# A change to a kernel

A Trainium2 kernel in Tile for eight cores. Each change is traced through the code before it is run; then its result is given, and at the end why.

## The inputs

From the reference program:

~~~python
kernel_name = 'mk_prb_d1_jaxref_r8_3ebd5c'
~~~

The reference program's inputs, by name, type and shape, before any split over the cores:

~~~text
L0_attn_hidden_states: bfloat16 [16, 512, 128]
L0_attn_Wq: bfloat16 [128, 128]
L0_attn_bq: bfloat16 [128]
L0_attn_Wk: bfloat16 [128, 128]
L0_attn_bk: bfloat16 [128]
L0_attn_Wv: bfloat16 [128, 128]
L0_attn_bv: bfloat16 [128]
L0_attn_Wo: bfloat16 [128, 128]
L0_attn_bo: bfloat16 [128]
L0_attn_rel_k: bfloat16 [41, 8]
L0_attn_rel_v: bfloat16 [41, 8]
L0_ffn_g1: bfloat16 [128]
L0_ffn_g2: bfloat16 [128]
L0_ffn_Wq: bfloat16 [128, 128]
L0_ffn_Wkc: bfloat16 [32, 128]
L0_ffn_Wvc: bfloat16 [32, 128]
L0_ffn_Wo: bfloat16 [128, 128]
L0_ffn_Wr: bfloat16 [8, 128]
L0_ffn_expert_bias: bfloat16 [8]
L0_ffn_sW1: bfloat16 [128, 128]
L0_ffn_sW2: bfloat16 [128, 128]
L0_ffn_sW3: bfloat16 [128, 128]
L0_ffn_eW1: bfloat16 [8, 128, 128]
L0_ffn_eW2: bfloat16 [8, 128, 128]
L0_ffn_eW3: bfloat16 [8, 128, 128]
~~~

## The kernel

This version passes the check below. Parts that the changes do not touch are left out, as marked.

~~~python
import numpy as np
import ml_dtypes
import concourse.tile as tile
import concourse.bass as bass
from concourse import mybir
F32 = mybir.dt.float32
F32R = mybir.dt.float32r
BF = mybir.dt.bfloat16
AF = mybir.ActivationFunctionType
OP = mybir.AluOpType
AX = mybir.AxisListType
BIG = 1e30
def input_shard_spec():
    return {"L0_attn_hidden_states": (("core_a", "core_b", "hbm"), None, None)}
def _consts():
# ... lines 16 to 43 left out
    mbd = np.zeros((4, 4, 8, 32)); seli = np.zeros((4, 4, 8, 4, 32))
    for j in range(4):
        mbd[:, j, :, 3 - j::4] = 1
    for i in range(4):
        for d in range(8):
            seli[i, :, d, i, d] = 1
    c["mbd"] = mbd.reshape(128, 32); c["seli"] = seli.reshape(128, 128)
    return c
def kernel(tc, ins, outs):
    nc = tc.nc
    V, A, G, T = nc.vector, nc.scalar, nc.gpsimd, nc.tensor
    def full(t):
        return t[tuple(slice(None) for _ in t.shape)]
# ... lines 57 to 60 left out
    names = ["ident", "sel", "mr0", "ind", "ohk", "ohv", "mbd", "seli"]
# ... lines 62 to 66 left out
    from contextlib import ExitStack
    RT32 = float(np.sqrt(32.0))
    with ExitStack() as es:
        P1 = es.enter_context(tc.sbuf_pool(name="p1", bufs=1))
        PA = es.enter_context(tc.sbuf_pool(name="pa", bufs=2))
        DP = es.enter_context(tc.tile_pool(name="dp", bufs=1, space=bass.MemoryType.DRAM))
        cur = {}
        def ring(shape, dt=F32, name="S"):
            return cur["ps"].tile(shape, dt, name=name, tag="S", bufs=cur["nS"])
        def misc(shape, dt=F32, name="M"):
            return cur["ps"].tile(shape, dt, name=name, tag="M", bufs=cur["nM"])
        def avb(shape, name):
            return cur["ps"].tile(shape, F32, name=name, tag="AV", bufs=1)
        def mm(out, lhsT, rhs, start, stop=True, **k):
            T.matmul(out, lhsT=lhsT, rhs=rhs, start=start, stop=stop, skip_group_check=True, **k)
# ... lines 82 to 88 stand in the diff
        ID, IDF, MQ = C["ident"], CF[:, 0:128], CF[:, 128:640]
        def load(ap, shape, name, eng=nc.sync):
            t = P1.tile(shape, BF, name=name)
            eng.dma_start(out=t[:], in_=ap)
            return t
        nc.scalar.dma_start(out=CF[:], in_=cf_d[:, :])
        nc.scalar.dma_start(out=CB[:], in_=cb_d[:, :])
        fWq = load(F_("Wq"), [128, 128], "fWq")
        fWkc = load(F_("Wkc"), [32, 128], "fWkc")
        g12 = P1.tile([128, 2], BF, name="g12")
        nc.sync.dma_start(out=g12[:, 0:1], in_=F_("g1").unsqueeze(1))
        fWvc = load(F_("Wvc"), [32, 128], "fWvc")
        fWo = load(F_("Wo"), [128, 128], "fWo")
        aWq = load(A_("Wq"), [128, 128], "aWq")
        aWk = load(A_("Wk"), [128, 128], "aWk")
# ... lines 104 to 109 left out
        nc.sync.dma_start(out=cols[:, 0:1], in_=A_("bq").unsqueeze(1))
        nc.sync.dma_start(out=cols[:, 1:2], in_=A_("bk").unsqueeze(1))
        rk41 = load(rk, [41, 8], "rk41")
        rv41 = load(rv, [41, 8], "rv41")
        bvb = P1.tile([128, 128], BF, name="bvb")
        nc.sync.dma_start(out=bvb[:], in_=A_("bv").partition_broadcast(128))
        rvb = P1.tile([128, 2, 8], BF, name="rvb")
        nc.sync.dma_start(out=rvb[:], in_=bass.AP(rvt, 0, [[0, 128], [320, 2], [1, 8]]))
        aWo = load(A_("Wo"), [128, 128], "aWo")
        bob = P1.tile([128, 128], BF, name="bob")
        nc.sync.dma_start(out=bob[:], in_=A_("bo").partition_broadcast(128))
        nc.sync.dma_start(out=g12[:, 1:2], in_=F_("g2").unsqueeze(1))
        fWr = load(F_("Wr"), [8, 128], "fWr")
        ebb = P1.tile([128, 8], BF, name="ebb")
        nc.sync.dma_start(out=ebb[:], in_=F_("expert_bias").partition_broadcast(128))
        Wn = {}
        for n in ("1", "3", "2"):
            t = P1.tile([128, 9, 128], BF, name="Wn" + n)
# ... lines 128 to 134 stand in the diff
        A.activation(out=wup[:], in_=neg[:, 0:1], func=AF.Exp)
# ... lines 136 to 143 stand in the diff
            V.tensor_copy(out=VF[:, 1, :, 32 * s:32 * s + 32],
# ... lines 145 to 153 stand in the diff
        nmr = P1.tile([128, 8], F32, name="nmr")
        xnb = P1.tile([128, 8, 128], BF, name="xnb", tag="xnb")
        nx = P1.tile([128, 8, 128], F32, name="nx")
        g12f = P1.tile([128, 2], F32, name="g12f")
        V.tensor_copy(out=g12f[:, 0:1], in_=g12[:, 0:1])
        nh = P1.tile([128, 1024], BF, name="nh")
        nl = P1.tile([128, 1024], BF, name="nl")
        xnT = P1.tile([128, 1024], BF, name="xnT")
        for b in range(2):
            sl, cl = slice(4 * b, 4 * b + 4), slice(512 * b, 512 * b + 512)
            for t in range(4 * b, 4 * b + 4):
                V.bn_stats(out=st[:, t, :], in_=X[:, t, :])
            for t in range(4 * b, 4 * b + 4):
                V.bn_aggr(out=mv[:, t, :], in_=st[:, t, :])
            V.tensor_scalar(out=vv[:, b, 0, :], in0=mv[:, sl, 1], scalar1=1e-5, scalar2=None, op0=OP.add)
            V.tensor_scalar(out=vv[:, b, 1, :], in0=mv[:, sl, 1], scalar1=1.0 + 1e-6, scalar2=1e-11, op0=OP.mult, op1=OP.add)
            vf = vv[:, b].rearrange("p a b -> p (a b)")
            pw0 = G.tensor_tensor(out=vf, in0=vf, in1=neg[:, 0:8], op=OP.pow)
            V.scalar_tensor_tensor(out=nmr[:, sl], in0=mv[:, sl, 0], scalar=-1.0, in1=vv[:, b, 0, :], op0=OP.mult, op1=OP.mult)
            ptr = misc([128, 4, 128])
            for t in range(4):
                V.tensor_scalar(out=nx[:, 4 * b + t, :], in0=X[:, 4 * b + t, :], scalar1=mv[:, 4 * b + t, 0:1],
                                scalar2=vv[:, b, 1, t:t + 1], op0=OP.subtract, op1=OP.mult)
                T.transpose(ptr[:, t, :], nx[:, 4 * b + t, :], IDF)
            A.activation(out=nh[:, cl], in_=ptr[:].rearrange("p a b -> p (a b)"), func=AF.Identity, scale=g12f[:, 0:1])
            V.scalar_tensor_tensor(out=nl[:, cl], in0=ptr[:].rearrange("p a b -> p (a b)"), scalar=g12f[:, 0:1], in1=nh[:, cl],
                                   op0=OP.mult, op1=OP.subtract)
        ptw = misc([128, 8, 128], BF)
# ... lines 182 to 207 stand in the diff
        WvT = P1.tile([128, 128], BF, name="WvT")
        WoT = P1.tile([128, 128], BF, name="WoT")
        SELQ = P1.tile([128, 512], BF, name="SELQ")
        D = P1.tile([128, 1], F32, name="D")
        bqk = P1.tile([128, 8], F32, name="bqk")
        WqTx = P1.tile([128, 512], BF, name="WqTx")
        WkTx = P1.tile([128, 512], BF, name="WkTx")
        Qn = P1.tile([128, 2, 4, 512], BF, name="Qn")
        Kn = P1.tile([128, 2, 4, 512], BF, name="Kn")
        MT = P1.tile([128, 128 * 8], BF, name="MT")
        MR = P1.tile([128, 160], BF, name="MR")
        ML = P1.tile([128, 160], BF, name="ML")
        Va = P1.tile([128, 16, 17, 16], BF, name="Va")
        BV = P1.tile([128, 2, 16, 8], F32, name="BV")
        xn = P1.tile([128, 8, 128], F32, name="xn", tag="xn")
        RS = {}
        def late_memsets():
            with tc.issue_after(pw0.ins):
                late_memsets_()
        def late_memsets_():
            G.memset(rkrep[:], 0.0)
            G.memset(TB[:], 0.0)
            G.memset(Va[:], 0.0)
            G.memset(Va[:, :, 0:16, 8:9], 1.0)
            for i in range(2):
                G.memset(rwt[i][:], 0.0)
            for i in range(NRS):
                G.memset(rst[i][:], 0.0)
            for t in range(8):
                G.tensor_scalar(out=xn[:, t, :], in0=X[:, t, :], scalar1=mv[:, t, 0:1], scalar2=vv[:, t // 4, 0, t % 4:t % 4 + 1],
                                op0=OP.subtract, op1=OP.mult)
        def xnt(b):
            ptb = misc([128, 4, 128], BF)
            for t in range(4 * b, 4 * b + 4):
                A.activation(out=xnb[:, t, :], in_=X[:, t, :], func=AF.Identity, scale=vv[:, b, 0, t % 4:t % 4 + 1], bias=nmr[:, t:t + 1])
                T.transpose(ptb[:, t % 4, :], xnb[:, t, :], ID)
            A.copy(out=xnT[:, 512 * b:512 * b + 512], in_=ptb[:].rearrange("p a b -> p (a b)"))
        def selw():
            cf = P1.tile([128, 2], F32, name="cf_")
            V.tensor_copy(out=cf[:], in_=cols[:, 2:4])
            V.tensor_tensor(out=D[:], in0=cf[:, 0:1], in1=cf[:, 1:2], op=OP.subtract)
            V.scalar_tensor_tensor(out=SELQ[:], in0=C["mr0"], scalar=D[:], in1=C["sel"], op0=OP.mult, op1=OP.add)
            pwk = misc([128, 512])
            mm(pwk[:], aWk[:], C["sel"], True)
            A.copy(out=WkTx[:], in_=pwk[:])
            pwq = misc([128, 512])
            mm(pwq[:], aWq[:], SELQ[:], True)
            A.copy(out=WqTx[:], in_=pwq[:])
        def selb():
            pb = misc([128, 16])
            for hg in range(4):
                mm(pb[:, hg:hg + 1], SELQ[:, hg * 128:hg * 128 + 128], cols[:, 0:1], hg == 0)
            for hg in range(4):
                mm(pb[:, 4 + hg:5 + hg], C["sel"][:, hg * 128:hg * 128 + 128], cols[:, 1:2], False, False)
                mm(pb[:, 4 + hg:5 + hg], C["sel"][:, hg * 128:hg * 128 + 128], cols[:, 3:4], False)
            V.tensor_copy(out=bqk[:], in_=pb[:, 0:8])
        def qk(b, hg, k):
            pq = misc([128, 512])
            mm(pq[:], (WkTx if k else WqTx)[:, hg * 128:hg * 128 + 128], xnT[:, b * 512:b * 512 + 512], True)
            if k:
                V.scalar_tensor_tensor(out=Kn[:, b, hg, :], in0=pq[:], scalar=bqk[:, 4 + hg:5 + hg], in1=C["ind"], op0=OP.add, op1=OP.add)
            else:
                V.scalar_tensor_tensor(out=Qn[:, b, hg, :], in0=pq[:], scalar=bqk[:, hg:hg + 1], in1=MQ, op0=OP.add, op1=OP.mult)
        def reltabs():
            V.tensor_copy(out=rkrep[:, :, 0:8], in_=rk41[:].unsqueeze(1).to_broadcast([41, 4, 8]))
            pt_ = misc([128, 70])
            mm(pt_[:], rkrep[:].rearrange("p a b -> p (a b)"), C["ohk"][0:41, :], True)
            for g in range(4):
                V.tensor_copy(out=TB[32 * g:32 * g + 32, g, :], in_=pt_[32 * g:32 * g + 32, :])
            pf_ = misc([128, 4, 8])
            for m in range(4):
                mm(pf_[:, m, :], C["ohv"][0:41, m * 128:m * 128 + 128], rv41[:], m == 0)
            ft = P1.tile([128, 4, 8], BF, name="ft")
            V.tensor_copy(out=ft[:], in_=pf_[:])
            fd = DP.tile([512, 8], BF, name="fd")
            nc.sync.dma_start(out=fd[:].rearrange("(m p) d -> p m d", p=128), in_=ft[:])
            fdt = fd[:].tensor
            nc.sync.dma_start(out=MT[:], in_=bass.AP(fdt, 0, [[8, 128], [1, 1024]]))
            nc.sync.dma_start(out=MR[:], in_=bass.AP(fdt, 128 * 8, [[8, 128], [1, 160]]))
            nc.sync.dma_start(out=ML[:], in_=bass.AP(fdt, 275 * 8, [[8, 128], [1, 160]]))
        def wts1():
            p_ = misc([128, 4, 128], BF)
            T.transpose(p_[:, 0, :], aWv[:], ID)
            T.transpose(p_[:, 1, :], fWo[:], ID)
            T.transpose(p_[:, 2, :], aWo[:], ID)
            T.transpose(p_[:, 3, 0:8], fWr[:], ID[0:8, 0:8])
            V.tensor_copy(out=WvT[:], in_=p_[:, 0, :])
            V.tensor_copy(out=WofT[:], in_=p_[:, 1, :])
            V.tensor_copy(out=WoT[:], in_=p_[:, 2, :])
            V.tensor_copy(out=WrT[:], in_=p_[:, 3, 0:8])
            for v in range(2):
                V.tensor_tensor(out=BV[:, v], in0=bvb[:].rearrange("p (h d) -> p h d", d=8),
                                in1=rvb[:, v, :].unsqueeze(1).to_broadcast([128, 16, 8]), op=OP.add)
        def vals(b):
            pvv = misc([128, 4, 128])
            for t in range(4):
                mm(pvv[:, t, :], xnT[:, (4 * b + t) * 128:(4 * b + t) * 128 + 128], WvT[:], t == 0)
# ... lines 305 to 331 stand in the diff
            def __call__(self):
                self.k += 1
                upto = len(self.items) * self.k // self.n
# ... lines 335 to 341 stand in the diff
                po = avb([128, 512], "po")
                for kt in range(4):
# ... lines 344 to 360 stand in the diff
        lg = P1.tile([128, 8, 8], F32, name="lg")
# ... lines 362 to 370 stand in the diff
                                       accum_out=ss[:, 0, t:t + 1])
            sl = slice(4 * b, 4 * b + 4)
            V.tensor_scalar(out=ss[:, 1, sl], in0=ss[:, 0, sl], scalar1=1 / 128.0, scalar2=1e-6, op0=OP.mult, op1=OP.add)
            G.tensor_tensor(out=ss[:, 1, sl], in0=ss[:, 1, sl], in1=neg[:, 0:4], op=OP.pow)
            if b == 0:
                V.tensor_copy(out=g12f[:, 1:2], in_=g12[:, 1:2])
            for t in range(4 * b, 4 * b + 4):
                G.tensor_scalar(out=nx[:, t, :], in0=X2[:, t, :], scalar1=ss[:, 1, t:t + 1], scalar2=None, op0=OP.mult)
        def res2(b):
            cl = slice(512 * b, 512 * b + 512)
            pt2 = misc([128, 4, 128])
            for t in range(4):
                T.transpose(pt2[:, t, :], nx[:, 4 * b + t, :], IDF)
            p2 = pt2[:].rearrange("p a b -> p (a b)")
            A.activation(out=nh[:, cl], in_=p2, func=AF.Identity, scale=g12f[:, 1:2])
            V.scalar_tensor_tensor(out=nl[:, cl], in0=p2, scalar=g12f[:, 1:2], in1=nh[:, cl], op0=OP.mult, op1=OP.subtract)
            pl = misc([128, 4, 8])
            for t in range(4):
                tok = slice(512 * b + 128 * t, 512 * b + 128 * t + 128)
                mm(pl[:, t, :], nh[:, tok], WrT[:], t == 0, False)
                mm(pl[:, t, :], nl[:, tok], WrT[:], False)
            V.tensor_tensor(out=lg[:, 4 * b:4 * b + 4, :], in0=pl[:], in1=ebb[:].unsqueeze(1).to_broadcast([128, 4, 8]), op=OP.add)
            for t in range(4 * b, 4 * b + 4):
                V.max(out=tk[:, t, :], in_=lg[:, t, :])
        def route():
            t1b = tk[:, :, 0:1].to_broadcast([128, 8, 8])
            t2b = tk[:, :, 1:2].to_broadcast([128, 8, 8])
            rt = P1.tile([128, 4, 8, 8], F32, name="rt")
            V.tensor_tensor(out=rt[:, 0], in0=lg[:], in1=t1b, op=OP.subtract)
            A.activation(out=rt[:, 1], in_=rt[:, 0], func=AF.Exp)
            rz = P1.tile([128, 6, 8], F32, name="rz")
            V.tensor_tensor(out=rz[:, 1, :].unsqueeze(2), in0=tk[:, :, 1:2], in1=tk[:, :, 0:1], op=OP.subtract)
            A.activation(out=rz[:, 1, :], in_=rz[:, 1, :], func=AF.Exp)
            V.tensor_reduce(out=rz[:, 0, :], in_=rt[:, 1], axis=AX.X, op=OP.add)
            V.reciprocal(out=rz[:, 0, :], in_=rz[:, 0, :])
            V.scalar_tensor_tensor(out=rz[:, 1, :], in0=rz[:, 1, :], scalar=-1.0, in1=rz[:, 0, :], op0=OP.add, op1=OP.mult)
            A.activation(out=rz[:, 1, :], in_=rz[:, 1, :], func=AF.Exp)
            V.tensor_scalar(out=rz[:, 2, :], in0=rz[:, 1, :], scalar1=1.0, scalar2=None, op0=OP.add)
            V.reciprocal(out=rz[:, 2, :], in_=rz[:, 2, :])
            V.tensor_tensor(out=rz[:, 3, :], in0=rz[:, 1, :], in1=rz[:, 2, :], op=OP.mult)
            V.tensor_tensor(out=rz[:, 4, :], in0=rz[:, 2, :], in1=rz[:, 3, :], op=OP.subtract)
            V.tensor_tensor(out=rt[:, 2], in0=lg[:], in1=t2b, op=OP.is_ge)
            V.tensor_tensor(out=rt[:, 2], in0=rt[:, 2], in1=rz[:, 3, :].unsqueeze(2).to_broadcast([128, 8, 8]), op=OP.mult)
            V.tensor_tensor(out=rt[:, 3], in0=lg[:], in1=t1b, op=OP.is_ge)
            V.tensor_tensor(out=rt[:, 3], in0=rt[:, 3], in1=rz[:, 4, :].unsqueeze(2).to_broadcast([128, 8, 8]), op=OP.mult)
            cmb = P1.tile([128, 64], BF, name="cmb")
            V.tensor_tensor(out=cmb[:].rearrange("p (e t) -> p t e", e=8), in0=rt[:, 2], in1=rt[:, 3], op=OP.add)
            pc = misc([64, 128], BF)
            T.transpose(pc[:], cmb[:], ID)
            cmT = P1.tile([64, 128], BF, name="cmT")
            V.tensor_copy(out=cmT[:], in_=pc[:])
            cd = DP.tile([64, 128], BF, name="cd")
            nc.sync.dma_start(out=cd[:], in_=cmT[:])
            for b in range(2):
                cbr = P1.tile([128, 8, 512], BF, name="CBR", tag=f"u{b + 1}")
                nc.sync.dma_start(out=cbr[:], in_=cd[:].rearrange("(e t) q -> e (t q)", e=8)[:, b * 512:b * 512 + 512].partition_broadcast(128))
                CBR.append(cbr)
        xb = P1.tile([128, 8, 128], F32, name="xb", tag="xn")
        def xbias():
            G.tensor_tensor(out=xb[:, 4:8], in0=X[:, 4:8], in1=bob[:].unsqueeze(1).to_broadcast([128, 4, 128]), op=OP.add)
            G.tensor_tensor(out=xb[:, 0:4], in0=X[:, 0:4], in1=bob[:].unsqueeze(1).to_broadcast([128, 4, 128]), op=OP.add)
            G.tensor_tensor(out=X2[:], in0=X2[:], in1=xb[:], op=OP.add)
        ob = P1.tile([128, 8, 128], BF, name="ob", tag="xnb")
        cpad = [P1.tile([128, 4, 4, 32], BF, name=f"cpad{i}") for i in range(2)]
# ... lines 435 to 568 stand in the diff
            n = (hi - lo) * 128
            every = P1.tile([128, 8, n], BF, name="every", tag=tag)
            with tc.collective(replica_groups=[list(range(8))], shared_outs=[every[:]], sems=1) as cc:
                (recv,) = cc.sems
                cc.remote_dma_broadcast_einops(every[:], ob[:, lo:hi, :].rearrange("p t e -> p (t e)"), remote_sem=recv,
                                               repeat="R p f -> S p R f")
                cc.wait_inc(recv, 16, acquire=[every[:]])
            b, q = lo // 4, lo % 4
            for r in range(8):
# ... lines 578 to 628 stand in the diff
~~~

## The check

Each version is built for the chip and then run in the instruction-level simulator with its race detector on. The run must end, and the outputs must be finite and agree with the reference within bounds. A version can fail by a data race, a semaphore race, a deadlock, NaN or inf, wrong values, a read of memory that it has not written, or a refusal by the build. The simulator fills memory that was never written with NaN and refuses most reads of bytes that still belong to an earlier tile. Tile gives a tile its slot at its first write; tiles of one tag take their slots in the order in which the code first writes them, while other ready work may be reordered; a deadlock over slots is found when the kernel is built.

## Change 1, to the kernel above

~~~diff
--- before.py
+++ after.py
@@ -82,7 +82,7 @@
         cur.update(ps=es.enter_context(tc.psum_pool(name="ps", bufs=1)), nS=2, nM=3)
         X = P1.tile([128, 8, 128], BF, name="X")
         for b in range(2):
-            nc.sync.dma_start(out=X[:, 4 * b:4 * b + 4, :], in_=x[b].rearrange("(q p) e -> p q e", p=128))
+            (nc.scalar if b else nc.sync).dma_start(out=X[:, 4 * b:4 * b + 4, :], in_=x[b].rearrange("(q p) e -> p q e", p=128))
         CF = P1.tile([128, 640], F32, name="CF")
         CB = P1.tile([128, w], BF, name="CB")
         C = {n: CB[:, offs[n][0]:offs[n][0] + offs[n][1]] for n in names}
@@ -128,7 +128,17 @@
             nc.sync.dma_start(out=t[:, 0:8, :], in_=F_("eW" + n).rearrange("e f d -> f e d"))
             nc.sync.dma_start(out=t[:, 8, :], in_=F_("sW" + n))
             Wn[n] = t
-        QKf = P1.tile([128, 4, 1024], BF, name="QKf", tag="u2")
+        Qs = P1.tile([97, 4, 1024], BF, name="Qs", tag="u2")
+        Ks = P1.tile([97, 1024], BF, name="Ks")
+        wsrc = P1.tile([128, 512], BF, name="wsrc")
+        V.memset(wsrc[:], 0.0)
+        V.memset(Ks[96:97], -198.0)
+        V.memset(Qs[96:97], 1.0)
+        def warm(n, rhs):
+            pj = ring([128, 512])
+            for _ in range(n):
+                mm(pj[:], wsrc[:, 0:128], rhs, True)
+        warm(22, wsrc[:])
         neg = P1.tile([128, 16], F32, name="neg")
         G.memset(neg[:], -0.5)
         wup = P1.tile([128, 1], F32, name="wup")
@@ -136,8 +146,6 @@
         zf = P1.tile([128, 128], F32, name="zf")
         G.memset(zf[:], 0.0)
         G.memset(zf[:, 64:96], 1.0)
-        b35 = P1.tile([128, 1], F32, name="b35")
-        G.memset(b35[:], -35.0)
         VF = P1.tile([128, 2, 8, 128], F32R, name="VF", tag="u1")
         V.tensor_copy(out=VF[:, 0], in_=zf[:].unsqueeze(1).to_broadcast([128, 8, 128]))
         for s in range(4):
@@ -145,9 +153,9 @@
                           in_=(zf[:, 64:96] if s == 3 else zf[:, 0:32]).unsqueeze(1).to_broadcast([128, 8, 32]))
         rkrep = P1.tile([41, 4, 32], BF, name="rkrep")
         TB = P1.tile([128, 4, 70], BF, name="TB")
-        rwt = [P1.tile([128, 16, 101], BF, name=f"rw{i}") for i in range(2)]
+        rwt = [P1.tile([128, 4, 4, 101], BF, name=f"rw{i}") for i in range(2)]
         NRS = 3
-        rst = [P1.tile([128, 16, 192], BF, name=f"rs{i}") for i in range(NRS)]
+        rst = [P1.tile([128, 16 * 288 + 96], BF, name=f"rs{i}") for i in range(NRS)]
         st = P1.tile([128, 8, 6], F32, name="st")
         mv = P1.tile([128, 8, 2], F32, name="mv")
         vv = P1.tile([128, 2, 2, 4], F32, name="vv")
@@ -182,26 +190,33 @@
         T.transpose(ptw[:, 0, :], fWq[:], ID)
         T.transpose(ptw[:, 1, 0:32], fWkc[:], ID[0:32, 0:32])
         T.transpose(ptw[:, 2, 0:32], fWvc[:], ID[0:32, 0:32])
-        WqfT = P1.tile([128, 128], BF, name="WqfT")
-        WkTr = P1.tile([128, 4, 32], BF, name="WkTr")
+        WqTr = P1.tile([128, 4, 3, 32], BF, name="WqTr")
+        WkTr = P1.tile([128, 3, 32], BF, name="WkTr")
         WvfT = P1.tile([128, 32], BF, name="WvfT")
-        V.tensor_copy(out=WqfT[:], in_=ptw[:, 0, :])
-        V.tensor_copy(out=WkTr[:], in_=ptw[:, 1, 0:32].unsqueeze(1).to_broadcast([128, 4, 32]))
+        V.tensor_copy(out=WkTr[:], in_=ptw[:, 1, 0:32].unsqueeze(1).to_broadcast([128, 3, 32]))
+        V.tensor_copy(out=WqTr[:], in_=ptw[:, 0, :].rearrange("p (h d) -> p h d", h=4).unsqueeze(2).to_broadcast([128, 4, 3, 32]))
         V.tensor_copy(out=WvfT[:], in_=ptw[:, 2, 0:32])
-        for b in range(2):
+        def fproj(b, h):
             cl = slice(512 * b, 512 * b + 512)
-            for k, wt in ((1, WkTr[:].rearrange("p a b -> p (a b)")), (0, WqfT[:])):
-                pq = misc([128, 512])
-                mm(pq[:], wt, nh[:, cl], True, False)
-                mm(pq[:], wt, nl[:, cl], False)
-                A.copy(out=QKf[:, 2 * k, cl], in_=pq[:])
-                V.tensor_tensor(out=QKf[:, 2 * k + 1, cl], in0=pq[:], in1=QKf[:, 2 * k, cl], op=OP.subtract)
-        pv = misc([128, 8, 32])
-        for t in range(8):
-            mm(pv[:, t, :], nh[:, t * 128:t * 128 + 128], WvfT[:], t == 0, False)
-            mm(pv[:, t, :], nl[:, t * 128:t * 128 + 128], WvfT[:], False)
-        V.tensor_copy(out=VF[:, 0, :, 0:32], in_=pv[:])
-        V.tensor_copy(out=VF[:, 1, :, 32:64], in_=pv[:])
+            wt = WkTr[:] if h < 0 else WqTr[:, h]
+            dst = Ks[:, cl] if h < 0 else Qs[:, h, cl]
+            lo = 32 if h < 0 else 64
+            pq = misc([96, 512])
+            mm(pq[:], wt.rearrange("p a b -> p (a b)"), nh[:, cl], True, False)
+            mm(pq[:], wt.rearrange("p a b -> p (a b)"), nl[:, cl], False)
+            A.copy(out=dst[0:96], in_=pq[:])
+            V.tensor_tensor(out=dst[lo:lo + 32], in0=pq[lo:lo + 32], in1=dst[lo:lo + 32], op=OP.subtract)
+        def fvals(b):
+            pv = misc([128, 4, 32])
+            for t in range(4):
+                cl = slice(512 * b + t * 128, 512 * b + t * 128 + 128)
+                mm(pv[:, t, :], nh[:, cl], WvfT[:], t == 0, False)
+                mm(pv[:, t, :], nl[:, cl], WvfT[:], False)
+            V.tensor_copy(out=VF[:, 0, 4 * b:4 * b + 4, 0:32], in_=pv[:])
+            V.tensor_copy(out=VF[:, 1, 4 * b:4 * b + 4, 32:64], in_=pv[:])
+        for h in (-1, 0, 1):
+            fproj(0, h)
+        fvals(0)
         WT = {n: P1.tile([128, 9, 128], BF, name="WT" + n) for n in ("1", "3", "2")}
         WofT = P1.tile([128, 128], F32, name="WofT")
         WrT = P1.tile([128, 8], BF, name="WrT")
@@ -305,27 +320,29 @@
             for v in range(2):
                 V.tensor_tensor(out=Va[:, 8 * b + v:8 * b + 8:2, 0:16, 0:8], in0=pvv[:].rearrange("p t (h d) -> p t h d", d=8),
                                 in1=BV[:, v].unsqueeze(1).to_broadcast([128, 4, 16, 8]), op=OP.add)
-        def near(b, qt, hg):
-            rw = rwt[(b * 4 + qt) % 2]
+        def near(b, hg, qt):
+            u = 4 * b + hg
+            rw = rwt[u % 2]
             pr_ = misc([128, 280])
             mm(pr_[:], Qn[:, b, hg, qt * 128:qt * 128 + 128], TB[:].rearrange("p a b -> p (a b)"), True)
-            (A.copy if b == 0 else V.tensor_copy)(out=rw[:, 4 * hg:4 * hg + 4, 0:70], in_=pr_[:].rearrange("p (a b) -> p a b", a=4))
-            if hg == 3:
-                rd = DP.tile([128, 1616], BF, name=f"rd{b}{qt}")
-                nc.sync.dma_start(out=rd[:], in_=rw[:].rearrange("p a b -> p (a b)"))
-                rs = rst[(b * 4 + qt) % NRS]
-                RS[b, qt] = rs
+            (A.copy if u < 2 else V.tensor_copy)(out=rw[:, qt, :, 0:70], in_=pr_[:].rearrange("p (a b) -> p a b", a=4))
+            if qt == 3:
+                rd = DP.tile([128, 1616], BF, name=f"rd{u}")
+                nc.sync.dma_start(out=rd[:], in_=rw[:].rearrange("p a b c -> p (a b c)"))
+                rs = RS[u] = rst[u % NRS]
+                rsv = rs[:, 0:16 * 288].rearrange("p (a c) -> p a c", c=288)
                 for i in range(4):
                     src = bass.AP(rd[:].tensor, 32 * i * 1616 + 31, [[1615, 32], [101, 16], [1, 70]])
-                    nc.sync.dma_start(out=rs[32 * i:32 * i + 32, :, 32 * i + 13:32 * i + 83], in_=src)
+                    nc.sync.dma_start(out=rsv[32 * i:32 * i + 32, :, 96 + 32 * i + 13:96 + 32 * i + 83], in_=src)
         def moew(n, lo, hi):
             pa = misc([128, 8, 128], BF)
             for e in range(lo, hi):
                 T.transpose(pa[:, e - lo, :], Wn[n][:, e, :], ID)
             A.copy(out=WT[n][:, lo:hi, :], in_=pa[:, 0:hi - lo, :])
         from functools import partial as F
-        pre = [F(xnt, 0), selw, selb, late_memsets] + [F(qk, 0, hg, k) for hg in range(4) for k in (0, 1)]
-        pre += [reltabs] + [F(near, 0, 0, hg) for hg in range(4)] + [wts1, F(vals, 0)] + [F(near, 0, 1, hg) for hg in range(4)]
+        pre = [F(fproj, 0, 2), F(fproj, 0, 3), F(xnt, 0), selw, selb, F(qk, 0, 0, 0), late_memsets, reltabs]
+        pre += [F(fproj, 1, h) for h in (-1, 0, 1)] + [F(fvals, 1)] + [F(near, 0, 0, qt) for qt in range(4)] + [F(fproj, 1, h) for h in (2, 3)]
+        pre += [F(qk, 0, 0, 1), F(qk, 0, 1, 0)] + [F(near, 0, 1, qt) for qt in range(4)] + [F(qk, 0, 1, 1), wts1, F(vals, 0)]
         class Filler:
             def __init__(self, items, slots):
                 self.items, self.n, self.k, self.done = items, slots, 0, 0
@@ -335,7 +352,7 @@
                 while self.done < upto:
                     self.items[self.done]()
                     self.done += 1
-        OT = P1.tile([128, 1024], F32, name="OT")
+        OA = P1.tile([128, 8, 4, 32], F32, name="OA")
         fill = Filler(pre, 16)
         for b in range(2):
             for pr in range(2):
@@ -344,17 +361,22 @@
                     s = ring([128, 2, 512])
                     for j in range(2):
                         h = 2 * pr + j
-                        hs, ks, qs = slice(32 * h, 32 * h + 32), slice(b * 512 + kt * 128, b * 512 + kt * 128 + 128), slice(b * 512, b * 512 + 512)
-                        for i, (kp, qp) in enumerate(((2, 0), (2, 1), (3, 0))):
-                            mm(s[:, j, :], QKf[hs, kp, ks], QKf[hs, qp, qs], i == 0, i == 2)
-                    p = PA.tile([128, 2, 512], F32R, name="pfx", tag="pt", bufs=8)
-                    A.activation(out=p[:], in_=s[:], func=AF.Exp, scale=1.0 / RT32, bias=b35[:])
+                        mm(s[:, j, :], Ks[:, b * 512 + kt * 128:b * 512 + kt * 128 + 128], Qs[:, h, b * 512:b * 512 + 512], True)
+                    p = PA.tile([128, 2, 512], F32R, name="pfx", tag="pt", bufs=6)
+                    A.activation(out=p[:], in_=s[:], func=AF.Exp, scale=1.0 / RT32)
                     for j in range(2):
                         mm(po[:], VF[:, j, b * 4 + kt, :], p[:, j, :], kt == 0 and j == 0, kt == 3 and j == 1)
                     fill()
-                rl = PA.tile([64, 512], F32, name="rl")
-                V.reciprocal(out=rl[:], in_=po[64:128, :])
-                V.tensor_tensor(out=OT[64 * pr:64 * pr + 64, b * 512:b * 512 + 512], in0=po[0:64, :], in1=rl[:], op=OP.mult)
+                pe_ = PA.tile([128, 512], F32, name="pe_")
+                V.tensor_copy(out=pe_[:], in_=po[:])
+                pt3 = misc([128, 4, 128])
+                for t in range(4):
+                    T.transpose(pt3[:, t, :], pe_[:, 128 * t:128 * t + 128], IDF)
+                rl = PA.tile([128, 4, 2], F32, name="rl")
+                V.reciprocal(out=rl[:], in_=pt3[:, :, 64:128:32])
+                V.tensor_tensor(out=OA[:, 4 * b:4 * b + 4, 2 * pr:2 * pr + 2, :],
+                                in0=pt3[:, :, 0:64].rearrange("p t (h d) -> p t h d", h=2),
+                                in1=rl[:].unsqueeze(3).to_broadcast([128, 4, 2, 32]), op=OP.mult)
         X2 = P1.tile([128, 8, 128], F32, name="X2")
         ss = P1.tile([128, 2, 8], F32, name="ss")
         junk = P1.tile([128, 128], F32, name="junk")
@@ -362,9 +384,14 @@
         tk = P1.tile([128, 8, 8], F32, name="tk")
         CBR = []
         def res(b):
+            po2 = misc([128, 4, 128])
+            for t in range(4):
+                T.transpose(po2[:, t, :], OA[:, 4 * b + t].rearrange("p h d -> p (h d)"), IDF)
+            OT = PA.tile([128, 4, 128], F32, name="OT", tag="pe_")
+            A.copy(out=OT[:], in_=po2[:])
             pw = misc([128, 4, 128])
             for t in range(4):
-                mm(pw[:, t, :], OT[:, b * 512 + t * 128:b * 512 + t * 128 + 128], WofT[:], t == 0)
+                mm(pw[:, t, :], OT[:, t, :], WofT[:], t == 0)
             V.tensor_tensor(out=X2[:, 4 * b:4 * b + 4, :], in0=pw[:], in1=xn[:, 4 * b:4 * b + 4, :], op=OP.add)
             for t in range(4 * b, 4 * b + 4):
                 V.scalar_tensor_tensor(out=junk[:], in0=X2[:, t, :], scalar=1.0, in1=X2[:, t, :], op0=OP.mult, op1=OP.mult,
@@ -435,134 +462,131 @@
         for i in range(2):
             G.memset(cpad[i][:], 0.0)
         LA = P1.tile([128, 8, 16], F32, name="LA")
-        acc = P1.tile([128, 4, 128], F32, name="acc")
-        qcs, cms, ptl = {}, {}, {}
-        def sub_max(b, qt, gp):
-            if gp == 0:
-                cms[b, qt] = PA.tile([128, 16], F32, name="cm")
-            cm = cms[b, qt]
-            rs = RS[b, qt]
-            q0 = qt * 128
-            lo, hi = max(0, q0 - 32), min(512, q0 + 160)
-            n = (hi - lo) // 2
-            s = ring([128, 2, 512])
-            for hg in range(4):
-                for j in range(2):
-                    g = 2 * gp + j
-                    mm(s[:, j, hg * n:hg * n + n], Qn[32 * g:32 * g + 32, b, hg, q0:q0 + 128],
-                       Kn[32 * g:32 * g + 32, b, hg, lo:hi:2], hg == 0, False)
-            for j in range(2):
-                g = 2 * gp + j
-                mm(s[:, j, 0:4 * n].rearrange("p (a n) -> p a n", a=4), ID,
-                   rs[:].rearrange("p (a g) k -> p a g k", g=4)[:, :, g, lo - q0 + 32:hi - q0 + 32:2], False)
-                V.tensor_reduce(out=cm[:].rearrange("p (hg g) -> p hg g", g=4)[:, :, g],
-                                in_=s[:, j, 0:4 * n].rearrange("p (a n) -> p a n", a=4), axis=AX.X, op=OP.max)
-        def set_c(b, qt, off):
-            cp = cpad[(4 * b + qt) % 2]
-            V.tensor_scalar(out=cp[:, :, :, 24], in0=cms[b, qt][:].rearrange("p (hg g) -> p hg g", g=4),
-                            scalar1=-1.0, scalar2=-off, op0=OP.mult, op1=OP.add)
+        PD = P1.tile([128, 4, 16, 168], BF, name="PD")
+        qcs, cms, xes = {}, {}, {}
+        def sub_max(u, g):
+            b, hg = u // 4, u % 4
+            if g == 0:
+                cms[u] = PA.tile([128, 4, 4], F32, name="cm")
+            rs = RS[u]
+            s = misc([128, 4, 96])
+            for qt in range(4):
+                q0 = qt * 128
+                lo = min(max(q0 - 32, 0), 320)
+                mm(s[:, qt, :], Qn[32 * g:32 * g + 32, b, hg, q0:q0 + 128], Kn[32 * g:32 * g + 32, b, hg, lo:lo + 192:2], qt == 0, False)
+            for qt in range(4):
+                q0 = qt * 128
+                lo = min(max(q0 - 32, 0), 320)
+                k0, k1 = max(q0 - 32, 0), min(q0 + 160, 512)
+                base = (qt * 4 + g) * 288 + 96 + k0 - q0 + 32
+                mm(s[:, qt, (k0 - lo) // 2:(k1 - lo) // 2], ID, rs[:, base:base + k1 - k0:2], False)
+            V.tensor_reduce(out=cms[u][:, :, g], in_=s[:], axis=AX.X, op=OP.max)
+        def set_c(u, off):
+            b, hg = u // 4, u % 4
+            cp = cpad[u % 2]
+            V.tensor_scalar(out=cp[:, :, :, 24], in0=cms[u][:], scalar1=-1.0, scalar2=-off, op0=OP.mult, op1=OP.add)
             pc_ = misc([128, 4, 128])
-            for hg in range(4):
-                mm(pc_[:, hg, :], cp[:, hg].rearrange("p a b -> p (a b)"), ID, hg == 0)
-            qc = PA.tile([128, 4, 128], BF, name="qc")
-            qcs[b, qt] = qc
-            V.tensor_tensor(out=qc[:], in0=pc_[:], in1=Qn[:, b, :, qt * 128:qt * 128 + 128], op=OP.add)
-        def prep(b, qt):
-            return [F(sub_max, b, qt, 0), F(sub_max, b, qt, 1), F(set_c, b, qt, 55.0)]
-        def scores(b, qt, kt, gp):
-            qc, rs = qcs[b, qt], RS[b, qt]
-            if gp == 0:
-                ptl[b, qt, kt] = PA.tile([128, 4, 4, 128], BF, name="pt", tag="pt", bufs=8)
-            pt = ptl[b, qt, kt]
-            s = ring([128, 2, 4, 128])
-            for hg in range(4):
-                for j in range(2):
-                    g = 2 * gp + j
-                    mm(s[:, j, hg, :], Kn[32 * g:32 * g + 32, b, hg, kt * 128:kt * 128 + 128],
-                       qc[32 * g:32 * g + 32, hg, :], hg == 0, abs(kt - qt) > 1)
-            for j in range(2):
-                for hg in range(4):
-                    h = 4 * hg + 2 * gp + j
-                    if kt == qt:
-                        mm(s[:, j, hg, :], rs[:, h, 32:160], ID, False)
-                    elif kt == qt - 1:
-                        mm(s[96:128, j, hg, 0:32], rs[0:32, h, 0:32], ID[0:32, 0:32], False, tile_position=(0, 96))
-                    elif kt == qt + 1:
-                        mm(s[0:32, j, hg, 96:128], rs[96:128, h, 160:192], ID[96:128, 96:128], False, tile_position=(96, 0))
-            A.activation(out=pt[:, 2 * gp:2 * gp + 2], in_=s[:], func=AF.Exp)
+            for qt in range(4):
+                mm(pc_[:, qt, :], cp[:, qt].rearrange("p a b -> p (a b)"), ID, qt == 0)
+            qc = qcs[u] = PA.tile([128, 512], BF, name="qc")
+            V.tensor_tensor(out=qc[:], in0=pc_[:].rearrange("p a b -> p (a b)"), in1=Qn[:, b, hg, :], op=OP.add)
+        def unit(u, items):
+            b, hg = u // 4, u % 4
+            fill = Filler(items, 8)
+            qc, rs = qcs[u], RS[u]
+            xt = avb([128, 512], "xt")
+            def av(kt, pt):
+                n1 = 128 * (kt + 1)
+                for v, q0, q1 in ((1, 0, n1), (0, n1, 512)):
+                    for g in range(4):
+                        h = 4 * hg + g
+                        if q1 > q0:
+                            mm(xt[32 * g:32 * g + 32, q0:q1], Va[:, 2 * (4 * b + kt) + v, h:h + 2, :].rearrange("p a b -> p (a b)"),
+                               pt[:, g, q0:q1], kt == 0 and v == 1, False, tile_position=(0, 32 * g))
+            def keep(kt, pt):
+                q0 = max(0, kt * 128 - 20)
+                q1 = min(512, kt * 128 + 148)
+                G.tensor_copy(out=PD[:, kt, 4 * hg:4 * hg + 4, q0 - kt * 128 + 20:q1 - kt * 128 + 20], in_=pt[:, :, q0:q1])
+            prev, pts = None, []
+            for kt in range(4):
+                pt = PA.tile([128, 4, 512], BF, name="pt", tag="pt", bufs=6)
+                for gp in range(2):
+                    s = ring([128, 2, 512])
+                    for j in range(2):
+                        g = 2 * gp + j
+                        mm(s[:, j, :], Kn[32 * g:32 * g + 32, b, hg, kt * 128:kt * 128 + 128], qc[32 * g:32 * g + 32, :], True, False)
+                    for j in range(2):
+                        g = 2 * gp + j
+                        def rel(qt, c, q0, q1):
+                            base = (qt * 4 + g) * 288 + 96 + c
+                            mm(s[:, j, qt * 128 + q0:qt * 128 + q1], rs[:, base:base + 128], ID[:, q0:q1], False)
+                        rel(kt, 32, 0, 128)
+                        if kt < 3:
+                            rel(kt + 1, -96, 0, 20)
+                        if kt > 0:
+                            rel(kt - 1, 160, 108, 128)
+                    A.activation(out=pt[:, 2 * gp:2 * gp + 2, :], in_=s[:], func=AF.Exp)
+                    if gp == 0 and prev is not None:
+                        av(*prev)
+                    fill()
+                if u != 4:
+                    keep(kt, pt)
+                prev = (kt, pt)
+                pts.append(prev)
+            if u == 4:
+                for p in pts:
+                    keep(*p)
+            av(*prev)
+            if hg == 0:
+                xes[b] = PA.tile([128, 4, 512], BF, name="xe")
+            V.tensor_copy(out=xes[b][:, hg, :], in_=xt[:])
         def tail(b, qt):
             st_ = {}
-            def av(kt):
-                if kt == 0:
-                    st_["xt"] = avb([128, 4, 128], "xt")
-                xt = st_["xt"]
-                var = 0 if kt < qt else 1
-                for hg in range(4):
-                    for g in range(4):
-                        mm(xt[32 * g:32 * g + 32, hg, :], Va[:, 2 * (4 * b + kt) + var, 4 * hg + g:4 * hg + g + 2, :].rearrange("p a b -> p (a b)"),
-                           ptl[b, qt, kt][:, g, hg, :], kt == 0 and hg == 0, False, tile_position=(0, 32 * g))
+            t_ = 4 * b + qt
             def band():
                 bd = misc([128, 16, 32])
-                st_["bd"] = bd
                 first = [True] * 4
-                pv4 = ptl[b, qt, qt][:].rearrange("p a b q -> p (a b) q")
-                sets = [(pv4, i, jj, MT, 124 - 4 * (8 * i + jj)) for jj in range(8) for i in range(4)]
-                l = [(ptl[b, qt, qt - 1][:].rearrange("p a b q -> p (a b) q"), 0, jj, ML, 124 - 4 * jj - 108) for jj in range(0, 5)] if qt > 0 else []
-                r = [(ptl[b, qt, qt + 1][:].rearrange("p a b q -> p (a b) q"), 3, jj, MR, 124 - 4 * (24 + jj)) for jj in range(3, 8)] if qt < 3 else []
+                sets = [(qt, 20 + 4 * (8 * i + jj), i, jj, MT, 124 - 4 * (8 * i + jj)) for jj in range(8) for i in range(4)]
+                l = [(qt - 1, 148 + 4 * jj, 0, jj, ML, 124 - 4 * jj - 108) for jj in range(0, 5)] if qt > 0 else []
+                r = [(qt + 1, 4 * (jj - 3), 3, jj, MR, 124 - 4 * (24 + jj)) for jj in range(3, 8)] if qt < 3 else []
                 for k in range(5):
                     sets += l[k:k + 1] + r[k:k + 1]
-                for pv_, i, jj, mt, s0 in sets:
-                    qq = 32 * i + 4 * jj
-                    mm(bd[32 * i:32 * i + 32, :, 4 * jj:4 * jj + 4], mt[:, 8 * s0:8 * s0 + 32], pv_[:, :, qq:qq + 4],
+                for kt, col, i, jj, mt, s0 in sets:
+                    mm(bd[32 * i:32 * i + 32, :, 4 * jj:4 * jj + 4], mt[:, 8 * s0:8 * s0 + 32], PD[:, kt, :, col:col + 4],
                        first[i], False, tile_position=(0, 32 * i))
                     first[i] = False
-                u4 = PA.tile([128, 16, 32], BF, name="u4")
-                st_["u4"] = u4
+                u4 = st_["u4"] = PA.tile([128, 16, 32], BF, name="u4", tag="u4", bufs=4)
                 V.tensor_tensor(out=u4[:], in0=bd[:], in1=C["mbd"].unsqueeze(1).to_broadcast([128, 16, 32]), op=OP.mult)
             def comp():
-                xt, u4 = st_["xt"], st_["u4"]
+                u4 = st_["u4"]
+                xc = misc([128, 4, 128])
                 for i in range(4):
                     for g in range(4):
-                        mm(xt[32 * g:32 * g + 32, :, 32 * i:32 * i + 32], C["seli"][:, 32 * i:32 * i + 32],
-                           u4[:, 4 * g:4 * g + 4, :], False, tile_position=(0, 32 * g))
-                xe = PA.tile([128, 4, 128], BF, name="xe")
-                st_["xe"] = xe
-                V.tensor_copy(out=xe[:], in_=xt[:])
+                        mm(xc[32 * g:32 * g + 32, :, 32 * i:32 * i + 32], C["seli"][:, 32 * i:32 * i + 32],
+                           u4[:, g:16:4, :], i == 0, False, tile_position=(0, 32 * g))
+                xf = st_["xf"] = PA.tile([128, 4, 128], BF, name="xf")
+                V.tensor_tensor(out=xf[:], in0=xc[:], in1=xes[b][:, :, qt * 128:qt * 128 + 128], op=OP.add)
             def norm():
-                xe = st_["xe"]
+                xf = st_["xf"]
                 pn = misc([128, 16, 32], BF)
                 for hg in range(4):
-                    T.transpose(pn[:, 4 * hg:4 * hg + 4, :].rearrange("p a b -> p (a b)"), xe[:, hg, :], ID)
-                t_ = 4 * b + qt
+                    T.transpose(pn[:, 4 * hg:4 * hg + 4, :].rearrange("p a b -> p (a b)"), xf[:, hg, :], ID)
                 V.tensor_copy(out=LA[:, t_, :], in_=pn[:, :, 8])
                 ra = PA.tile([128, 16], F32, name="ra")
                 V.reciprocal(out=ra[:], in_=LA[:, t_, :])
-                an = PA.tile([128, 16, 8], BF, name="an")
-                st_["an"] = an
+                an = st_["an"] = PA.tile([128, 16, 8], BF, name="an")
                 V.tensor_tensor(out=an[:], in0=pn[:, :, 0:8], in1=ra[:].unsqueeze(2).to_broadcast([128, 16, 8]), op=OP.mult)
             def back():
                 pa_ = misc([128, 128], BF)
                 T.transpose(pa_[:], st_["an"][:].rearrange("p a b -> p (a b)"), ID)
-                aT = PA.tile([128, 128], BF, name="aT")
-                st_["aT"] = aT
+                aT = st_["aT"] = PA.tile([128, 128], BF, name="aT")
                 V.tensor_copy(out=aT[:], in_=pa_[:])
             def wo():
-                t_ = 4 * b + qt
                 pw_ = misc([128, 128])
                 mm(pw_[:], st_["aT"][:], WoT[:], True)
-                if b == 0:
-                    V.tensor_tensor(out=acc[:, qt, :], in0=pw_[:], in1=X2[:, t_, :], op=OP.add)
-                else:
-                    V.tensor_tensor(out=ob[:, t_, :], in0=pw_[:], in1=X2[:, t_, :], op=OP.add)
-            return [F(av, 0), F(av, 1), F(av, 2), F(av, 3), band, comp, norm, back, wo]
-        def block(b, qt, items):
-            fill = Filler(items, 8)
-            for kt in range(4):
-                for gp in range(2):
-                    scores(b, qt, kt, gp)
-                    fill()
+                V.tensor_tensor(out=X2[:, t_, :], in0=pw_[:], in1=X2[:, t_, :], op=OP.add)
+            return [band, comp, norm, back, wo]
         def mix(*lists):
-            n = sum(len(l) for l in lists)
             keyed = [((i + 0.5) / len(l), k, f) for k, l in enumerate(lists) for i, f in enumerate(l)]
             return [f for _, _, f in sorted(keyed, key=lambda t: (t[0], t[1]))]
         def gather(lo, hi, tag):
@@ -578,51 +602,47 @@
                 nc.sync.dma_start(
                     out=outs[0][2 * r + b].rearrange("(q p) e -> p q e", p=128)[:, q:q + hi - lo, :],
                     in_=every[:, r, :].rearrange("p (t e) -> p t e", t=hi - lo))
-        for f in prep(0, 0):
+        def prep(u):
+            return [F(sub_max, u, g) for g in range(4)] + [F(set_c, u, 55.0)]
+        def ops(u):
+            return [F(qk, u // 4, u % 4, 0), F(qk, u // 4, u % 4, 1)] + [F(near, u // 4, u % 4, qt) for qt in range(4)]
+        for f in prep(0):
             f()
-        e0 = [F(near, 0, 2, hg) for hg in range(4)] + [F(res, 0), F(res, 1), xbias, F(xnt, 1)]
-        e1 = [F(near, 0, 3, hg) for hg in range(4)] + [F(res2, 0)] + [F(qk, 1, hg, k) for hg in range(4) for k in (0, 1)]
-        e2 = [F(res2, 1), route, F(vals, 1)] + [F(near, 1, 0, hg) for hg in range(4)]
-        e3 = [F(moew, "1", 0, 8), F(moew, "3", 0, 8), F(moew, "2", 0, 8)] + [F(near, 1, 1, hg) for hg in range(4)]
-        block(0, 0, mix(prep(0, 1), e0))
-        block(0, 1, mix(tail(0, 0), prep(0, 2), e1))
-        block(0, 2, mix(tail(0, 1), prep(0, 3), e2))
-        block(0, 3, mix(tail(0, 2), e3))
-        PM = es.enter_context(tc.sbuf_pool(name="pm", bufs=3))
-        moew("1", 8, 9)
-        moew("3", 8, 9)
-        moew("2", 8, 9)
-        for f in tail(0, 3):
-            f()
-        for b in range(2):
+        extra = {0: [F(res, 0), F(res, 1), xbias, F(xnt, 1)], 1: [F(res2, 0), F(res2, 1), route], 2: [F(vals, 1), F(moew, "1", 0, 8)],
+                 3: [F(moew, "3", 0, 8), F(moew, "2", 0, 8)]}
+        t0 = [tail(0, qt) for qt in range(4)]
+        late = {4: [t[0] for t in t0], 5: t0[0][1:] + t0[1][1:], 6: t0[2][1:] + t0[3][1:]}
+        for u in range(8):
+            a = ops(u + 2) if u < 6 else []
+            c = prep(u + 1) if u < 7 else []
+            x_ = extra.get(u, [])
+            l = late.get(u, [])
+            unit(u, mix(a + c, x_ + l))
+        for n in ("1", "3", "2"):
+            moew(n, 8, 9)
+        def moe(b, items):
+            fill = Filler(items, 9)
             tok = slice(b * 512, b * 512 + 512)
             pm = avb([128, 4, 128], "pm")
             for i, e in enumerate((8, 0, 1, 2, 3, 4, 5, 6, 7)):
                 ab = ring([128, 2, 512])
                 mm(ab[:, 0, :], WT["1"][:, e, :], nh[:, tok], True)
                 mm(ab[:, 1, :], WT["3"][:, e, :], nh[:, tok], True)
-                sa = PM.tile([128, 512], BF, name="sa")
-                A.activation(out=sa[:], in_=ab[:, 0, :], func=AF.Silu)
-                h = PM.tile([128, 512], BF, name="h")
-                V.tensor_tensor(out=h[:], in0=ab[:, 1, :], in1=sa[:], op=OP.mult)
+                hm = PA.tile([128, 3, 512], BF, name="hm", tag="pt", bufs=6)
+                sa = hm[:, 0, :]
+                A.activation(out=sa, in_=ab[:, 0, :], func=AF.Silu)
+                h = hm[:, 1, :]
+                V.tensor_tensor(out=h, in0=ab[:, 1, :], in1=sa, op=OP.mult)
                 if e < 8:
-                    h2 = PM.tile([128, 512], BF, name="h2")
-                    (G if e % 2 else V).tensor_tensor(out=h2[:], in0=h[:], in1=CBR[b][:, e, :], op=OP.mult)
+                    h2 = hm[:, 2, :]
+                    (G if e % 2 else V).tensor_tensor(out=h2, in0=h, in1=CBR[b][:, e, :], op=OP.mult)
                     h = h2
                 for t in range(4):
                     mm(pm[:, t, :], h[:, t * 128:t * 128 + 128], WT["2"][:, e, :], i == 0 and t == 0, i == 8)
-            if b == 0:
-                V.tensor_tensor(out=ob[:, 0:4, :], in0=pm[:], in1=acc[:], op=OP.add)
-            else:
-                V.tensor_tensor(out=X2[:, 4:8, :], in0=pm[:], in1=X2[:, 4:8, :], op=OP.add)
-        for f in prep(1, 0):
-            f()
+                fill()
+            V.tensor_tensor(out=ob[:, 4 * b:4 * b + 4, :], in0=pm[:], in1=X2[:, 4 * b:4 * b + 4, :], op=OP.add)
+        tails = [tail(1, qt) for qt in range(4)]
+        moe(0, mix(tails[0], tails[1], tails[2], tails[3]))
         gather(0, 4, "u1")
-        block(1, 0, mix(prep(1, 1), [F(near, 1, 2, hg) for hg in range(4)]))
-        block(1, 1, mix(tail(1, 0), prep(1, 2), [F(near, 1, 3, hg) for hg in range(4)]))
-        block(1, 2, mix(tail(1, 1), prep(1, 3)))
-        block(1, 3, mix(tail(1, 2)))
-        gather(4, 7, "u2")
-        for f in tail(1, 3):
-            f()
-        gather(7, 8, "u3")
+        moe(1, [])
+        gather(4, 8, "u2")
~~~

### Trace

1. Inventory, in the diff's order.
 - X's second half loads on the scalar queue.
 - `QKf` becomes `Qs` [97,4,1024] (tag u2) and `Ks` [97,1024]. `wsrc` and `warm` (ring bank pair) are new, and `b35` goes.
 - `rst` grows from 16·192 to 16·288+96 elements. `rwt` keeps its bytes.
 - `fproj` and `fvals` use misc banks, and the `pre` list is new.
 - The first attention uses one K=97 matmul; `pt` has 6 bufs; `pe_`, `pt3` and `OA` are new, and `rl` changes shape.
 - `res` transposes `OA` into `OT` (tag pe_).
 - `sub_max`, `set_c` and `unit` work per head group u, `PD` and `xes` are filled per head group, and `tail` works per query tile.
 - `moe` uses `hm` (tag pt); PM, `acc` and tag u3 go; two gathers remain.

2. Is the K=97 score the old one? `fproj` copies rows 0:96. It replaces Ks rows 32:64 and Qs rows 64:96 by the remainder. The products are khi·qhi, klo·qhi and khi·qlo. Row 96 gives -198·1, exact in BF16, and -198/5.657 = -35.0, the old bias. Rows 96:97 are written by `V.memset` before any read. The subtraction has one PSUM input and one SBUF input at one start partition. Equal.

3. Do the `pre` items arrive in time? There are 27 items over 16 calls. After 4 calls 27·4//16 = 6 are done, and `fproj(0,2)` and `fproj(0,3)` are items 0 and 1. After 8 calls 13 are done, and `fvals(1)` is item 11. After 12 calls 20 are done, and `fproj(1,3)` is item 17. Each precedes its reader.

4. Normalising: VF puts ones in columns 64:96 (j=0) and 96:128 (j=1), so `pt3[:, :, 64:128:32]` picks the two sums, 64 and 96. `OA` takes heads 2pr and 2pr+1. `res` transposes back to (h d) rows, as `WofT` needs. The operands are one PSUM and one SBUF.

5. Skewed table: `near` sends block a = qt·4+g to columns 96+32i+13 onward. For `rel` with qt = kt+1, c = -96 starts the block at column 0, in zero padding. With qt = kt-1, c = 160 reads columns 256 to 383; the last 96 are the next block's padding. Even for block 15 the end would be 15·288+384 = 4704, exactly the tile. `G.memset(rst[i][:], 0.0)` writes the padding. Nothing is out of bounds.

6. `sub_max` edges: for qt=0, lo=0 and the table covers 80 of 96 columns. For qt=1, lo=96 and it covers all 96. For qt=3, lo=320, k0=352, so columns 16:96. The start flag at qt=0 clears the whole bank's bits; the others overwrite first and then add, under the zero-region rule of the Trainium skill's PSUM page.

7. `av`: kt=0, v=1 starts on q 0:128; columns 128:512 find clear bits and overwrite. At kt=3, v=0 has an empty range, skipped by `if q1 > q0`. In `comp`, i=0 starts per quadrant g and i=1..3 overwrite their own columns. `u4[:, g:16:4, :]` matches the 4·hg+g head order of `PD`.

8. Is any `PD` hole read? kt=0 writes columns 20:168 and kt=3 writes 0:148. `l` reads 148:168 of kt ≤ 2, and `r` reads 0:20 of kt ≥ 1. No hole is touched. For u=4 the keeps come after the loop, whose filler has traced all four `band` calls, so batch 0's data is read before the overwrite.

9. Slots: could `mix(tails[0], ...)` deadlock? Four `comp` calls precede the first `norm`, and `xf` has 2 bufs. xc2 and xc3 hold two misc slots, and pn0 takes the third. Its transposes read xf0 and free it, and xf2 follows. `an` and `aT` go the same way. `u4` has 4 bufs for four bands. No cycle appears.

10. Rings across units: `rst[(u+2)%3]` is written while u and u+1 are read, so the three are distinct. `prep(u+1)` uses tables from the previous unit. PSUM is 2·2+3+1 = 8 banks.

11. Does SBUF hold it? `PD` alone is 4·16·168·2 = 21504 bytes, so a sum is due, per partition, each tile rounded up to 32.
 - X 2048, CF 2560, CB (128+512+512+512+70+512+32+128 columns) 4832, small loads 11·256+6·32 = 3008: 12448. This takes `aWv` as 128 columns and `cols` as a small tile, both from unprinted lines.
 - Wn 6912, u2 8192, Ks 2048, wsrc 1024, neg and wup 96, zf 512, u1 8192: 39424.
 - rkrep 256, TB 576, rwt 6464, rst 28224: 74944.
 - st, mv and vv 320, nmr and g12f 64, xnb 2048, nx 4096, nh, nl and xnT 6144: 87616.
 - WqTr, WkTr and WvfT 1024, WT 6912, WofT and WrT 544, WvT and WoT 512, SELQ 1024, D and bqk 64, WqTx and WkTx 2048: 99744.
 - Qn and Kn 16384, MT, MR and ML 2688, Va 8704, BV 1024, xn 4096, cf_ and ft 96: 132736.
 - OA 4096, X2 4096, ss, junk, lg and tk 1088, rt, rz, cmb and cmT 1600, cpad 2048, LA 512: 146176.
 - PD 21504: 167680.
 - PA: pt 24576, pe_ 4096, rl 64, cm 128, qc 2048, xe 8192, u4 4096, xf 2048, ra 128, an 512, aT 512: 46400.
 Total 214080 bytes.

12. The limit: the Trainium skill's SBUF page gives 224 KiB active less 16 KiB of descriptor scratch, about 208 KiB or 212992 bytes. The total is 1088 over. Without rounding, the small tiles save only a few hundred bytes. The old kernel comes to 190496 by the same count, so it fits. The one open point is whether the scratch is reserved in full here; with none of it the total would fit in 229376.

13. Remaining: `hm[:, 2, :]` is unread for e=8. `every` takes u1 and u2 after CBR's last reads in program order. X2 gets `wo` before each `moe` sum. Nothing fails there.

14. Weighing: the arithmetic, ordering and slots close. The fault that stands is the space total, met while the kernel is built, before any instruction runs. It rests on a narrow margin of about 1 KiB and on the scratch being reserved. The forecast is a refusal for lack of SBUF, with a pass as the close alternative.

Verdict before the run: the build refuses it (chance of passing: 46 in 100).

### Result

The version was refused by the build.

~~~text
ValueError: Not enough space for pool "pa" with 45.3125 kb per partition, max_allocated=0 in MemoryType.SB. There was 44.09375 kb per partition left
Pool allocated at kernel.py:82
~~~

## Trying a fix

Step 11 found this fault. Its PA sum, 46400 bytes, is the message's 45.3125 kb for pool "pa". The 44.09375 kb left, 45152 bytes, gives a shortfall of 1248, near the 1088 of step 12. A repair must free 1248 bytes; `wsrc` and `Ks` are dead when `cpad` is first written.

~~~diff
--- before.py
+++ after.py
@@ -130,6 +130,6 @@
             Wn[n] = t
         Qs = P1.tile([97, 4, 1024], BF, name="Qs", tag="u2")
-        Ks = P1.tile([97, 1024], BF, name="Ks")
-        wsrc = P1.tile([128, 512], BF, name="wsrc")
+        Ks = P1.tile([97, 1024], BF, name="Ks", tag="ksr")
+        wsrc = P1.tile([128, 512], BF, name="wsrc", tag="wsr")
         V.memset(wsrc[:], 0.0)
         V.memset(Ks[96:97], -198.0)
@@ -459,5 +459,5 @@
             G.tensor_tensor(out=X2[:], in0=X2[:], in1=xb[:], op=OP.add)
         ob = P1.tile([128, 8, 128], BF, name="ob", tag="xnb")
-        cpad = [P1.tile([128, 4, 4, 32], BF, name=f"cpad{i}") for i in range(2)]
+        cpad = [P1.tile([128, 4, 4, 32], BF, name=f"cpad{i}", tag=("wsr", "ksr")[i]) for i in range(2)]
         for i in range(2):
             G.memset(cpad[i][:], 0.0)
~~~

Each `cpad` tile takes 1024 bytes, and both now lie in slots of 1024 and 2048 bytes that exist anyway. That frees 2048 against a need of 1248, leaving 800. Their first writes, the `G.memset` calls, stand after `warm` and after the last score matmul on `Ks`, so the slot waits point backwards and form no cycle. The greater risk is a second fault, in slots or values, that the refused build never reached. Chance of passing: 66 in 100.

The patched version passed the check.

The run confirms that the patched version builds and passes: sharing two slots frees enough space. It does not test either tag alone; each saves 1024 bytes, so by the message's 1248 both are needed. The patch cures the fault and keeps every part of the change. It gives up an overlap: the second `cpad` tile's memset now waits for the last read of `Ks`. `rt`, also 1024 bytes, might share a slot in place of one `cpad` tile; that was not run. Nothing was run on a chip.

## Why change 1 failed

All SBUF pools open together, with tags and `bufs` counted, must fit in the SBUF space per partition. The rule comes from the message, and the Trainium skill's SBUF page agrees with about 208 KiB. The earlier kernel was protected by having no `PD` and a narrower `rst`, 21504 and 9792 bytes less; by the trace's count it took 190496.

On a chip. The build refuses this version, so no program exists and nothing reaches a chip.

The trace in hindsight. Step 11 decided it: its `PA` sum is exact, and its other sums recount correctly. One number is off: step 12's "The total is 1088 over" should be 1248 by the message. Under a limit of about 208 KiB that puts `P1` at about 167,700, in line with the 167680 of step 11. Step 11 took `aWv` and `cols` from unprinted lines. Step 12's doubt about the scratch is settled in effect: 45152 plus 167680 is 212832, close to 212992 and far from 229376. Steps 3, 5, 6 and 8 recount correctly. Step 9's slot order is kept in the patched version, which built.

To carry over. When a change adds a large resident tile such as `PD` and widens ring tiles such as `rst`, add up the bytes per partition of every SBUF pool open at the time, tags and bufs included, against about 208 KiB, since a shortfall of about 1 KiB is enough for the build to refuse.
